# A change to a kernel

A Trainium2 kernel in raw Bass. Each change is traced through the code before it is run; then its result is given, and at the end why.

## The inputs

The reference program's inputs, by name, type and shape:

~~~text
x: float32 [64, 128, 128]
ctx_1024: float32 [64, 120, 128]
L0_xattn_Wq: float32 [128, 128]
L0_xattn_bq: float32 [128]
L0_xattn_Wk: float32 [128, 128]
L0_xattn_bk: float32 [128]
L0_xattn_Wv: float32 [128, 128]
L0_xattn_bv: float32 [128]
L0_ffn_router_w: float32 [8, 128]
L0_ffn_actor_w1: float32 [50, 128]
L0_ffn_actor_b1: float32 [50]
L0_ffn_actor_w2: float32 [6, 50]
L0_ffn_actor_b2: float32 [6]
L0_ffn_gate_w: float32 [8, 336, 128]
L0_ffn_up_w: float32 [8, 336, 128]
L0_ffn_down_w: float32 [8, 128, 336]
~~~

## The kernel

This version passes the check below. Parts that the changes do not touch are left out, as marked.

~~~python
from contextlib import ExitStack
import numpy as np
import concourse.bass as bass
from concourse import mybir
F32 = mybir.dt.float32
F16 = mybir.dt.float16
U32 = mybir.dt.uint32
ALU = mybir.AluOpType
ACT = mybir.ActivationFunctionType
AX = mybir.AxisListType
P = 128
BATCHES, CTX = 64, 120
BB = 4
NT = BB * P
NC = BB * CTX
BLOCKS = BATCHES // BB
EXPERTS, HIDDEN = 8, 336
ROWS = P // EXPERTS
TILES = HIDDEN // ROWS
ALL = BLOCKS * TILES
ACTOR, KMAX = 50, 6
EPS = 1e-5
GELU_C, GELU_A = 0.7978845608028654, 0.044715
SCALE = float(P) ** -0.5
TINY = 2.0 ** -126
TANH_TOP = 30.0
# ... lines 27 to 33 stand in the diff
EARLY_GATES, EARLY_UPS, EARLY_SILUS = 5, 3, 3
HALF, LOGITS = 64, KMAX + EXPERTS
W_TOP = (2.0 ** 8, 2.0 ** 8, 2.0 ** 15, 2.0 ** 8)
H_SCALE = 2.0 ** -7
S_SCALE = 256.0
PART = TILES // 3
WEIGHT_PARTS = ((0, 0), (1, 0), (0, 1), (2, 0), (1, 1), (2, 1), (0, 2), (1, 2), (2, 2))
PARTS_BEFORE = ((1, 3, 7), (2, 5, 8), (4, 6, 9))
HIGH_AT = {3: 3, 5: 4, 7: 5, 8: 6, 9: 7, 13: 8}
LOW_AT = {3: 2, 4: 3, 6: 4, 8: 5, 10: 6, 12: 7, 14: 8}
FIRST_DOWN = 5
SKIPPED, LAST_LAG, FIRST_STILL = (10, 16), 5, 15
def program(nc, x, x_t, ctx_t, consts, consts16, gate_t, up_t, down_t, out):
    x_blocks = x.rearrange("(t b p) d -> t p b d", b=BB, p=P)
    out_blocks = out.rearrange("(t b p) d -> t p b d", b=BB, p=P)
    xt_blocks = x_t.rearrange("p (t n) -> t p n", n=NT)
    ctx_blocks = ctx_t.rearrange("p (t n) -> t p n", n=NC)
    row_kept = nc.dram_tensor("row_kept", (1, NT), F32, kind="Internal").ap()
    y_kept = nc.dram_tensor("y_kept", (NT, P), F32, kind="Internal").ap()
    p_kept = nc.dram_tensor("p_kept", (P, NT), F32, kind="Internal").ap()
    with ExitStack() as stack:
        def sb(name, shape, dt=F32):
            return stack.enter_context(nc.sbuf_tensor(name, shape, dt))
        def sem(name):
            return stack.enter_context(nc.semaphore(name))
        bank = [stack.enter_context(nc.psum_tensor(f"bank{k}", [P, 512], F32)) for k in range(8)]
        gate_bank, up_bank, y_bank, x0, x1 = bank[0:2], bank[2:5], bank[5], bank[6], bank[7]
# ... lines 61 to 66 left out
        ident_sb = const(P)
        wq_sb, wk_sb, wv_t, ar_t = (const(n) for n in (P, P, P, HALF))
        bq_col, bk_col, b1_col, is_actor = (const(1) for _ in range(4))
# ... lines 70 to 78 left out
        ones_col = sb("ones_col", [P, 1])
# ... lines 80 to 99 left out
        x_in = [sb(f"x_in{k}", [P, BB, P]) for k in range(2)]
        ctx_in = [sb(f"ctx_in{k}", [P, NC]) for k in range(2)]
        x2_all = sb("x2_all", [P, BLOCKS, BB, P])
# ... lines 103 to 109 left out
        xn_t, xn2_t = sb("xn_t", [P, NT]), sb("xn2_t", [P, NT])
# ... lines 111 to 115 left out
        xt_in, row_bc = sb("xt_in", [P, NT]), sb("row_bc", [P, NT])
        row = sb("row", [P, BB])
        row_bias = sb("row_bias", [P, BB])
        xn_nat, below = x2_all[:, BLOCKS - 2], x2_all[:, BLOCKS - 1].rearrange("p b d -> p (b d)")[:, 0:NC]
        probs = sb("probs", [P, BB, P])
        sums, inv_sum = sb("sums", [P, BB]), sb("inv_sum", [P, BB])
        probs_t = sb("probs_t", [CTX, BB * P])
        xn_hi = [sb(f"xn_hi{k}", [P, NT], F16) for k in range(2)]
        xn_lo = [sb(f"xn_lo{k}", [P, NT], F16) for k in range(2)]
        xn2_hi, xn2_lo = sb("xn2_hi", [P, NT], F16), sb("xn2_lo", [P, NT], F16)
# ... lines 126 to 142 left out
        score_t = sb("score_t", [2 * EXPERTS, NT], F16)
        score_bc = [sb(f"score_bc{k}", [P, NT]) for k in range(2)]
        spread_hi, spread_lo = sb("spread_hi", [P, NT], F16), sb("spread_lo", [P, NT], F16)
        unit_hi, unit_lo = sb("unit_hi", [P, NT], F16), sb("unit_lo", [P, NT], F16)
        silu = [sb(f"silu{k}", [P, NT]) for k in range(RING)]
        weighted = [sb(f"weighted{k}", [P, NT]) for k in range(RING)]
        hid_hi = [sb(f"hid_hi{k}", [P, NT], F16) for k in range(HRING)]
        hid_lo = [sb(f"hid_lo{k}", [P, NT], F16) for k in range(HRING)]
        y_sb, y_tok = sb("y_sb", [P, NT]), sb("y_tok", [P, NT])
        out_sb = [sb(f"out_sb{k}", [P, BB, P]) for k in range(2)]
        consts_in, consts16_in = sem("consts_in"), sem("consts16_in")
        weights_in = [sem(f"weights_in{n}") for n in range(9)]
        x_loaded = [sem(f"x_loaded{k}") for k in range(2)]
        xt_loaded, row_stored, row_in = sem("xt_loaded"), sem("row_stored"), sem("row_in")
        ctx_loaded = [sem(f"ctx_loaded{k}") for k in range(2)]
        setup_act, setup_pool, setup_dve = sem("setup_act"), sem("setup_pool"), sem("setup_dve")
        w_stat, w_sum_ready, w_max_ready, w_turned, w_top_ready, w_spread, w_chain, w_mul_ready, y_scale_ready = (
            sem(n) for n in ("w_stat", "w_sum_ready", "w_max_ready", "w_turned", "w_top_ready", "w_spread", "w_chain",
                             "w_mul_ready", "y_scale_ready"))
        w_hi_done, w_lo_done, warm_ready = [sem(f"w_hi_done{n}") for n in range(9)], sem("w_lo_done"), sem("warm_ready")
        ln1_stats, ln1_mv, ln1_ve, ln1_less, ln1_rstd, ln1_std, ln1_shift, xn_ready = (
            sem(n) for n in ("ln1_stats", "ln1_mv", "ln1_ve", "ln1_less", "ln1_rstd", "ln1_std", "ln1_shift", "xn_ready"))
        wq_chain, key_done, key_ready = sem("wq_chain"), sem("key_done"), sem("key_ready")
        t1_done, xnt_ready, kp_done, kt_ready, vp_done, v_ready = (
            sem(n) for n in ("t1_done", "xnt_ready", "kp_done", "kt_ready", "vp_done", "v_ready"))
        v_raw_ready, v_early_ready = sem("v_raw_ready"), sem("v_early_ready")
        ctx_early_in = {n: sem(f"ctx_early_in{n}") for n in EARLY[:2]}
        e_done, top_ready, below_ready, exp_done, sum_ready, inv_ready, pt_done, ptt_ready, o_done, x2_ready = (
            sem(n) for n in ("e_done", "top_ready", "below_ready", "exp_done", "sum_ready", "inv_ready", "pt_done",
                             "ptt_ready", "o_done", "x2_ready"))
        ln2_stats, ln2_mv, ln2_ve, ln2_less, ln2_rstd, ln2_shift, xn2_ready, t2_done, xn2t_ready = (
            sem(n) for n in ("ln2_stats", "ln2_mv", "ln2_ve", "ln2_less", "ln2_rstd", "ln2_shift", "xn2_ready",
                             "t2_done", "xn2t_ready"))
        hi_ready, lo_ready = sem("hi_ready"), sem("lo_ready")
        ar_top_ready, ar_hi_ready, ar_ready = sem("ar_top_ready"), sem("ar_hi_ready"), sem("ar_ready")
        halves_in = [sem(f"halves_in{k}") for k in range(2)]
        ah_done, a_ready, sq_ready, arg_ready, tanh_ready, gelu_ready, al_done, al_ready = (
            sem(n) for n in ("ah_done", "a_ready", "sq_ready", "arg_ready", "tanh_ready", "gelu_ready", "al_done",
                             "al_ready"))
        rmax_ready, rless_ready, rexp_ready, psum_ready, pinv_ready, prob_ready, apart_ready, ahead_ready = (
            sem(n) for n in ("rmax_ready", "rless_ready", "rexp_ready", "psum_ready", "pinv_ready",
                             "prob_ready", "apart_ready", "ahead_ready"))
        almax_ready, alfar_ready, cand_ready, kmin_ready, rank_ready, over_ready, score_ready = (
            sem(n) for n in ("almax_ready", "alfar_ready", "cand_ready", "kmin_ready", "rank_ready", "over_ready",
                             "score_ready"))
        s16hi_ready, s16_ready, st_done, st_ready, bc_done, bc_ready = (
            sem(n) for n in ("s16hi_ready", "s16_ready", "st_done", "st_ready", "bc_done", "bc_ready"))
        spread_hi_ready, score_up_ready, spread_lo_ready, units_in, rows_ready = (
            sem(n) for n in ("spread_hi_ready", "score_up_ready", "spread_lo_ready", "units_in", "rows_ready"))
        gate_done, up_done, silu_ready, weighted_ready, hid_ready, hid_hi_ready, hid_lo_ready, down_done = (
            sem(n) for n in ("gate_done", "up_done", "silu_ready", "weighted_ready", "hid_ready", "hid_hi_ready",
                             "hid_lo_ready", "down_done"))
# ... lines 195 to 200 stand in the diff
        def wait(eng, s, value):
            if not isinstance(value, int) or value > 0:
                eng.wait_ge(s, value)
        def is_block(n):
            return not isinstance(n, int) or 0 <= n < BLOCKS
        def is_tile(n):
            return not isinstance(n, int) or 0 <= n < ALL
        def upto(n):
            return min(n + 1, BLOCKS) if isinstance(n, int) else n + 1
        def late(t):
            return 1 if isinstance(t, int) and t == 0 else 0
        def gate_last(t, j):
            return isinstance(t, int) and t < LOOP_FIRST and j == 12 + late(t)
        def begun(t, j, early):
            return isinstance(t, int) and t == 0 and j < early
# ... lines 216 to 244 left out
        def weight_part(n):
            k, c = WEIGHT_PARTS[n]
            return k, slice(c * PART * P, (c + 1) * PART * P)
# ... lines 248 to 257 left out
        def _(sp):
            def load_x(n, par):
                wait(sp, x2_ready, n - 1)
                sp.dma_start(x_in[par][:], x_blocks[n]).then_inc(x_loaded[par], 16)
            def load_xt(n):
                wait(sp, xnt_ready, n)
                sp.dma_start(xt_in[:], xt_blocks[n]).then_inc(xt_loaded, 16)
            def spread_row(n):
# ... lines 266 to 269 left out
                wait(sp, xnt_ready, n)
                sp.dma_start(row_bc[:], row_kept.broadcast_to([P, NT])).then_inc(row_in, 16)
# ... lines 272 to 277 left out
            def load_weights(k, w):
                for c in range(3):
                    cols = slice(c * PART * P, (c + 1) * PART * P)
                    sp.dma_start(raw[k][:, cols], w[:, cols]).then_inc(weights_in[3 * k + c], 16)
# ... lines 282 to 295 left out
            def turned(dst, src):
                return sp.dma_start(dst[:].rearrange("p (b n) -> p b n", b=BB), src[:], transpose=True)
            def move_probs(n):
# ... lines 299 to 301 left out
                for q in range(4):
                    lo, hi = 32 * q, min(32 * (q + 1), CTX)
                    sp.dma_start(probs_t[lo:hi, :].rearrange("r (b i c) -> r b i c", b=BB, i=4),
# ... lines 305 to 315 left out
            def turn(t, par):
# ... lines 317 to 319 left out
                elif is_block(t - 2):
# ... lines 321 to 323 left out
                if by_dma:
                    turned(xn_hi[1 - par], xn2_hi).then_inc(halves_in[1 - par], 16)
                    sp.wait_ge(lo_ready, t + 2)
                if is_block(t + 3) and not (isinstance(t, int) and t == 0):
                    sp.dma_start(x_in[1 - par][:], x_blocks[t + 3]).then_inc(x_loaded[1 - par], 16)
# ... lines 329 to 342 left out
                    sp.wait_ge(spread_lo_ready, t + 1)
                if is_block(t + 4) and not is_early(t + 4) and not is_ahead(t + 4):
                    sp.dma_start(ctx_in[par][:], ctx_blocks[t + 4]).then_inc(ctx_loaded[par], 16)
                if is_block(t + 1):
                    turned(unit_hi, spread_hi).then_inc(units_in, 16)
                    turned(unit_lo, spread_lo).then_inc(units_in, 16)
            turns(sp, turn)
            sp.wait_ge(half_ready, 1)
            sp.dma_start(out_blocks[BLOCKS - 1][:, 0:2], out_sb[1][:, 0:2]).then_inc(stored[1], 16)
            sp.wait_ge(out_ready, BLOCKS)
            sp.dma_start(out_blocks[BLOCKS - 1][:, 2:BB], out_sb[1][:, 2:BB]).then_inc(stored[1], 16)
            sp.wait_ge(stored[0], 16 * (BLOCKS // 2))
            sp.wait_ge(stored[1], 16 * (BLOCKS // 2 + 1))
        @block.tensor
# ... lines 357 to 377 stand in the diff
            def values(n, par, dst=x0):
                wait_ctx(pe, n, par)
                if dst is x0 and is_early(n):
                    pe.wait_ge(bc_ready, 1)
                elif dst is x0:
                    pe.wait_ge(exp_done, n + 1)
                for b in range(BB):
                    last = mm(dst[0:CTX, b * P:(b + 1) * P], ctx_of(n, par)[:, b * CTX:(b + 1) * CTX], wv_t,
                              start=True, stop=True)
                last.then_inc(vp_done, 1)
            def attend(n, dst=x0):
                if by_squares(n):
                    pe.wait_ge(p_in, 64 * (n - FIRST_SQUARES + 1))
                else:
                    pe.wait_ge(ptt_ready, n + 1)
                if isinstance(n, int) and n in v_early:
                    pe.wait_ge(v_early_ready, n)
                else:
                    pe.wait_ge(v_ready, values_made(n))
# ... lines 397 to 402 stand in the diff
                pe.wait_ge(below_ready, 2)
                for b in range(BB):
                    last = transpose(x0[0:2 * EXPERTS, :].bitcast(F16)[:, b * P:(b + 1) * P], score16[:, b, :],
                                     ident16_sb)
                last.then_inc(st_done, 1)
            def score_broadcast(n):
# ... lines 409 to 420 stand in the diff
                pe.wait_ge(xn2t_ready, n + 1)
                for odd in range(2):
                    tokens = xn2_t[:].rearrange("p (h s n) -> p s h n", h=2, s=2)[:, odd]
                    last = mm(x1[odd * HALF:(odd + 1) * HALF, 0:2 * P].rearrange("p (h n) -> p h n", h=2), ar_t, tokens,
                              start=True, stop=True)
                last.then_inc(ah_done, 1)
            def actor_router_split(n, par):
                pe.wait_ge(halves_in[par], 16 * (n - par))
                if isinstance(n, int) and n == 2:
                    pe.wait_ge(ar_ready, 1)
                wait(pe, kt_ready, upto(n + 1))
                pe.wait_ge(kmin_ready, n)
                for w, x, first, final in ((ar_hi, xn_lo, True, False), (ar_lo, xn_hi, False, False),
                                           (ar_hi, xn_hi, False, True)):
                    for odd in range(2):
                        tokens = x[par][:].rearrange("p (h s n) -> p s h n", h=2, s=2)[:, odd]
                        last = mm(x1[odd * HALF:(odd + 1) * HALF, 0:2 * P].rearrange("p (h n) -> p h n", h=2), w[:],
                                  tokens, start=first, stop=final)
                last.then_inc(ah_done, 1)
            def probs_transposes(n, dst=x1):
                pe.wait_ge(exp_done, n + 1)
                if dst is x1:
# ... lines 443 to 447 left out
                for b in range(BB):
                    last = transpose(dst[0:CTX, b * P:(b + 1) * P], probs[:, b, 0:CTX], ident_sb)
                last.then_inc(pt_done, 1)
            def logits(n):
                pe.wait_ge(gelu_ready, n + 1)
                for h in range(2):
                    last = mm(x1[:, 2 * h * LOGITS:2 * (h + 1) * LOGITS], a_gelu2[:, h * P:(h + 1) * P], logits_sb,
                              start=True, stop=True)
                last.then_inc(al_done, 1)
            def last_transposes():
                pe.wait_ge(y_ready, BLOCKS)
                for b in range(BB):
                    last = transpose(y_bank[:, b * P:(b + 1) * P], y_sb[:, b * P:(b + 1) * P], ident_sb)
                last.then_inc(yt_done, 1)
            def keys(n, par, dst=x1):
                wait_ctx(pe, n, par)
                if is_ahead(n):
                    pe.wait_ge(v_raw_ready, 4)
                elif dst is x1 and not is_early(n):
                    wait(pe, kmin_ready, n - 1)
                if isinstance(n, int) and n == 0:
                    pe.wait_ge(key_ready, 2)
                mm(dst[:, 0:NC], key_t[:], ctx_of(n, par), start=True, stop=True).then_inc(kp_done, 1)
            def split_product(dst, w, tile, hi, lo, start, stop):
                cols = slice(tile * P, (tile + 1) * P)
                mm(dst, w_hi[w][:, cols], lo, start=start, stop=False)
                mm(dst, w_lo[w][:, cols], hi, start=False, stop=False)
                return mm(dst, w_hi[w][:, cols], hi, start=False, stop=stop)
            def weights_turned(i, lo, hi):
# ... lines 477 to 479 left out
                else:
                    pe.wait_ge(x2_ready, 2)
                transpose((gate_bank[0], y_bank)[i][0:hi - lo, 0:P], w_max[:, lo:hi], ident_sb).then_inc(w_turned, 1)
            def weights_spread(i, lo, hi):
                pe.wait_ge(w_top_ready, 2 * i + 2)
                mm((gate_bank[0], y_bank)[i][:, P:P + hi - lo], w_one[0:hi - lo, :], w_top[0:hi - lo, 2 * i:2 * i + 2],
                   start=True, stop=True).then_inc(w_spread, 1)
            def gate(t, par, j):
# ... lines 488 to 495 left out
                elif j == 0:
# ... lines 497 to 500 left out
                split_product(gate_bank[(par + j) % G_BANKS][:], 0, j, xn_hi[par][:], xn_lo[par][:], True, True)\
                    .then_inc(gate_done, 1)
            def up(t, par, j):
# ... lines 504 to 512 left out
                split_product(up_bank[j % U_BANKS][:], 1, j, xn_hi[par][:], xn_lo[par][:], True, True)\
# ... lines 514 to 525 left out
            def down_still(j):
                n = TILES * (BLOCKS - 1) + j
                cols = slice(j * P, (j + 1) * P)
                hi, lo = hid_hi[j % HRING], hid_lo[j % HRING]
                if j == FIRST_STILL:
                    pe.wait_ge(silu_ready, ALL)
                    pe.wait_ge(x2_ready, BLOCKS)
                    pe.wait_ge(kmin_ready, BLOCKS)
                pe.wait_ge(hid_lo_ready, n + 1)
                for b in range(BB):
                    tokens, dst = slice(b * P, (b + 1) * P), still_bank[b][:, 0:P]
                    mm(dst, lo[:, tokens], w_hi[2][:, cols], start=j == FIRST_STILL, stop=False)
                    mm(dst, hi[:, tokens], w_lo[2][:, cols], start=False, stop=False)
                    last = mm(dst, hi[:, tokens], w_hi[2][:, cols], start=False, stop=j == TILES - 1)
# ... lines 540 to 543 left out
            def turn(t, par):
                nxt = 1 - par
                for j in range(TILES):
                    if isinstance(t, int) and t == 0 and j == 1:
                        values(5, 1, x0)
                        weights_turned(1, 2, 4)
                    if isinstance(t, int) and t == 0 and j == 4:
                        weights_spread(1, 2, 4)
                        keys(KEYS_AHEAD, 0, x0)
                    if j == 5 and by_tensor(t + 1):
                        turn_x2(t + 1)
                    if j == 6 and by_tensor(t + 1):
                        actor_router(t + 1)
                    elif j == 5 and is_block(t + 1) and not by_tensor(t + 1):
# ... lines 558 to 564 left out
                    if j == 12 and is_block(t + 3) and not is_early(t + 3) and not is_ahead(t + 3):
                        keys(t + 3, nxt)
# ... lines 567 to 581 left out
                    elif last_down(t, j) is not None:
# ... lines 583 to 588 left out
                    elif is_last(t) and j >= LAG:
                        pass
                    elif is_tile(TILES * t + j - LAG):
                        if j >= LAG:
                            down(t, par, j - LAG)
                        else:
                            down(t - 1, nxt, j - LAG + TILES)
                    if gate_last(t, j):
                        gate(t, par, j + LEAD)
            pe.wait_ge(warm_ready, 1)
            for _ in range(WARM):
                mm(gate_bank[1][:], xn_hi[1][:, 0:P], xn_hi[1][:], start=True, stop=True)
            pe.wait_ge(consts_in, 16)
            pe.wait_ge(consts16_in, 16)
            key_weights()
            keys(0, 0)
            turn_x(0)
            keys(1, 1, up_bank[1])
            energies(0)
            values(0, 0, up_bank[2])
            values(1, 1, y_bank)
            probs_transposes(0)
            attend(0)
            turn_x(1, up_bank[0])
            keys(2, 0, gate_bank[1])
            energies(1)
            weights_turned(0, 0, 2)
# ... lines 616 to 626 stand in the diff
            logits(0)
            probs_transposes(1, up_bank[1])
            gate(0, 0, 0)
            pe.wait_ge(v_raw_ready, 1)
            values(4, 0, up_bank[2])
            gate(0, 0, 1)
            gate(0, 0, 2)
            score_transposes(0)
            pe.wait_ge(kmin_ready, 1)
            keys(5, 1, x1)
            score_broadcast(0)
            attend(1, y_bank)
            up(0, 0, 0)
            up(0, 0, 1)
# ... lines 641 to 645 left out
        def _(act):
            af = nc.scalar.activation
            def weight_high(n):
                k, cols = weight_part(n)
                act.wait_ge(w_mul_ready, 1 if k < 2 else 2)
                af(w_hi[k][:, cols], raw[k][:, cols], ACT.Copy, scale=w_mul[:, k:k + 1]).then_inc(w_hi_done[n], 1)
            def weight_sums(n):
                k, c = divmod(n, 3)
                cols = slice(c * PART * P, (c + 1) * PART * P)
                act.wait_ge(weights_in[n], 16)
                af(w_hi[k][:, cols], raw[k][:, cols], ACT.Square if k == 1 else ACT.Abs, accum_out=w_abs[:, k, c:c + 1])\
                    .then_inc(w_sum_ready, 1)
            def norm1(n, par, lo, hi):
                act.wait_ge(ln1_shift, n + 1)
                wait(act, t1_done, n)
                for b in range(lo, hi):
                    last = af(xn_nat[:, b, :], x_in[par][:, b, :], ACT.Identity, bias=shift1[:, b:b + 1],
                              scale=rstd1[par][:, b:b + 1])
                if hi == BB:
                    last.then_inc(xn_ready, 1)
            def norm2(n, lo, hi):
                act.wait_ge(ln2_shift, n + 1)
                if isinstance(n, int) and n <= 2:
                    act.wait_ge(t2_done, n)
                else:
                    act.wait_ge(lo_ready, n)
                for b in range(lo, hi):
                    last = af(xn2_nat[:, b, :], x2_all[:, n, b, :], ACT.Identity, bias=shift2[:, b:b + 1],
                              scale=rstd2[:, b:b + 1])
# ... lines 675 to 683 stand in the diff
                wait(act, lo_ready, n)
                af(xn2_t[:], x1[:], ACT.Copy).then_inc(xn2t_ready, 1)
            def x2_high(n, par):
                act.wait_ge(xn2t_ready, n + 1)
                wait(act, up_done, TILES * (n - 1))
                af(xn_hi[par][:], xn2_t[:], ACT.Copy).then_inc(hi_ready, 1)
            def token_high(n):
                act.wait_ge(xn2_ready, n + 1)
                af(xn2_hi[:], xn2_nat[:].rearrange("p b d -> p (b d)"), ACT.Copy).then_inc(hi_ready, 1)
            def actor_high():
                act.wait_ge(w_mul_ready, 2)
                af(ar_hi[:], ar_t, ACT.Copy, scale=w_mul[:, 3:4]).then_inc(ar_hi_ready, 1)
            def keys(n, src=x1):
                act.wait_ge(kp_done, n + 1)
                if is_ahead(n):
                    act.wait_ge(e_done, 2)
                elif not is_early(n):
                    wait(act, e_done, n)
                af(keys_of(n)[:], src[:, 0:NC], ACT.Identity, bias=key_col[:]).then_inc(kt_ready, 1)
            def values(n, src):
                act.wait_ge(vp_done, n + 1)
                af(v_early[n][:], src[0:CTX, :], ACT.Copy).then_inc(v_raw_ready, 1)
            def actor(n):
# ... lines 707 to 710 left out
                af(a_sb[:], x1[:, 0:2 * P], ACT.Identity, bias=b1_col,
                   scale=1.0 if by_tensor(n) else ar_scale[:]).then_inc(a_ready, 1)
            def square(n):
                act.wait_ge(a_ready, n + 1)
                af(x1[:, 0:2 * P], x1[:, 0:2 * P], ACT.Square, bias=b1_root[:],
                   scale=sq_scale[:] if by_tensor(n) else ar_root[:]).then_inc(sq_ready, 1)
            def tanh(n):
                act.wait_ge(arg_ready, n + 1)
                af(x1[:, 0:2 * P], x1[:, 0:2 * P], ACT.Tanh, bias=tanh_bias[:], scale=tanh_scale[:])\
                    .then_inc(tanh_ready, 1)
            def exps_by_batch(n, par):
# ... lines 722 to 725 left out
                for b in range(BB):
                    last = af(probs[:, b, 0:CTX], x0[:, b * CTX:(b + 1) * CTX], ACT.Exp, bias=row_bias[:, b:b + 1],
                              scale=rstd1[par][:, b:b + 1])
                last.then_inc(exp_done, 1)
            def exps(n):
# ... lines 731 to 733 left out
                af(probs[:, :, 0:CTX], below.rearrange("p (b n) -> p b n", b=BB), ACT.Exp).then_inc(exp_done, 1)
            def router_exps(n):
                act.wait_ge(rless_ready, n + 1)
                wait(act, prob_ready, n)
                af(route_exp[:], route_less[:], ACT.Exp).then_inc(rexp_ready, 1)
            def turned_probs(n, src=x1):
                act.wait_ge(pt_done, n + 1)
                wait(act, o_done, n)
                af(probs_t[:], src[0:CTX, :], ACT.Copy).then_inc(ptt_ready, 1)
            def score_copy(n):
                act.wait_ge(st_done, n + 1)
                wait(act, bc_done, n)
                af(score_t[:], x0[0:2 * EXPERTS, :].bitcast(F16)[:, 0:NT], ACT.Copy).then_inc(st_ready, 1)
            def score_spread(n, par):
                act.wait_ge(bc_done, n + 1)
                wait(act, weighted_ready, TILES * (n - 1))
                af(score_bc[par][:], x0[:], ACT.Copy).then_inc(bc_ready, 1)
            def spread_high(n):
                act.wait_ge(score_ready, n + 1)
                wait(act, units_in, 32 * (n - 1))
                af(spread_hi[:].rearrange("p (b e r) -> p b e r", b=BB, e=EXPERTS),
                   score[:].unsqueeze(3).broadcast_to([P, BB, EXPERTS, ROWS]), ACT.Copy, scale=S_SCALE)\
                    .then_inc(spread_hi_ready, 1)
            def last_copy():
                act.wait_ge(down_done, TILES * (BLOCKS - 1) + FIRST_STILL)
                act.wait_ge(y_moved, 64 * (BLOCKS - 1))
                af(y_sb[:], y_bank[:], ACT.Copy, scale=y_scale[:, 1:2]).then_inc(y_ready, 1)
            def high(t, j):
# ... lines 762 to 764 left out
                af(hid_hi[j % HRING][:], up_bank[j % U_BANKS][:], ACT.Copy).then_inc(hid_hi_ready, 1)
            def gated(t, par, j):
# ... lines 767 to 769 left out
                af(silu[j % RING][:], gate_bank[(par + j) % G_BANKS][:], ACT.Silu, scale=silu_scale[:])\
                    .then_inc(silu_ready, 1)
            def turn(t, par):
                nxt = 1 - par
                for j in range(TILES):
# ... lines 775 to 786 left out
                    if isinstance(t, int) and t == 0 and j == 1:
                        keys(5)
                    if isinstance(t, int) and t == 0 and j == 2:
                        values(5, x0)
# ... lines 791 to 796 left out
                    if j == 5 and by_tensor(t + 1):
                        keys(KEYS_AHEAD, x0)
# ... lines 799 to 817 left out
                    if j == 19 and is_block(t + 3) and not is_early(t + 3) and not is_ahead(t + 3):
                        keys(t + 3)
# ... lines 820 to 823 left out
                    if j == 0 and is_block(t + 1) and not by_tensor(t + 1):
                        token_high(t + 1)
                    if isinstance(t, int) and t == 0 and j == 15:
                        actor_high()
                    if isinstance(t, int) and t == 0 and j in HIGH_AT:
                        weight_high(HIGH_AT[j])
            act.dma_start(consts_sb[:], consts).then_inc(consts_in, 16)
            act.dma_start(consts16_sb[:], consts16).then_inc(consts16_in, 16)
            act.wait_ge(consts_in, 16)
            nc.scalar.preload_act_table(ACT.Exp)
            act.wait_ge(key_done, 1)
            af(key_t[:], gate_bank[0][:, 0:P], ACT.Copy, scale=SCALE).then_inc(key_ready, 1)
            af(key_col[:], gate_bank[0][:, P:P + 1], ACT.Copy, scale=SCALE).then_inc(key_ready, 1)
            act.wait_ge(key_ready, 2)
            act.wait_ge(setup_dve, 4)
            act.wait_ge(setup_pool, 7)
            keys(0)
            turned_x(0)
            keys(1, up_bank[1])
            norm1(1, 1, 0, 2)
            exps(0)
            norm1(1, 1, 2, BB)
            turned_probs(0)
            weight_sums(3)
            weight_sums(4)
            turned_x(1, up_bank[0])
            weight_sums(5)
            keys(2, gate_bank[1])
# ... lines 852 to 860 stand in the diff
            tanh(0)
            keys(4, up_bank[0])
            exps(1)
            weight_high(1)
            router_exps(0)
            nc.scalar.preload_act_table(ACT.Silu)
            gated(0, 0, 0)
            turned_probs(1, up_bank[1])
            weight_high(2)
            score_copy(0)
            gated(0, 0, 1)
            score_spread(0, 0)
            weight_sums(8)
            gated(0, 0, 2)
            values(4, up_bank[2])
            turns(act, turn)
        @block.gpsimd
        def _(pool):
            g = nc.gpsimd
            g.memset(xn_hi[1][:], 0.0).then_inc(warm_ready, 1)
# ... lines 881 to 884 left out
            g.memset(ones_col[:], 1.0).then_inc(setup_pool, 1)
# ... lines 886 to 892 left out
            def rstd_1(n, par):
# ... lines 894 to 898 left out
                else:
                    wait(pool, xn_ready, n)
                g.tensor_tensor(ve1[:], mv1[:, :, 1], eps_sb[:], ALU.add).then_inc(ln1_ve, 1)
# ... lines 902 to 906 left out
                if by_row:
                    g.tensor_tensor(std1[:], ve1[:], rstd1[par][:], ALU.mult).then_inc(ln1_std, 1)
                    pool.wait_ge(ln1_std, n - 1)
                    g.tensor_tensor(row[:], std1[:], less1[:], ALU.add).then_inc(ln1_shift, 1)
                else:
                    g.tensor_tensor(shift1[:], less1[:], rstd1[par][:], ALU.mult).then_inc(ln1_shift, 1)
            def add_row(n):
# ... lines 914 to 916 left out
                g.tensor_tensor(xn_t[:].rearrange("p (b n) -> p b n", b=BB),
                                xt_in[:].rearrange("p (b n) -> p b n", b=BB),
                                row_bc[:].rearrange("p (n b) -> p b n", b=BB), ALU.add).then_inc(xnt_ready, 1)
            def rstd_2(n):
                pool.wait_ge(ln2_mv, n + 1)
                wait(pool, xn2_ready, n)
                g.tensor_tensor(ve2[:], mv2[:, :, 1], eps_sb[:], ALU.add).then_inc(ln2_ve, 1)
# ... lines 924 to 929 left out
            def value_bias(n):
                pool.wait_ge(v_raw_ready, n - 1)
                g.tensor_tensor(v_early[n][:].rearrange("p (b d) -> p b d", b=BB),
                                v_early[n][:].rearrange("p (b d) -> p b d", b=BB),
                                bv_sb[0:CTX, :].unsqueeze(1).broadcast_to([CTX, BB, P]), ALU.add)\
                    .then_inc(v_early_ready, 1)
            def weight_high(n):
                k, cols = weight_part(n)
                pool.wait_ge(w_mul_ready, 1)
                g.tensor_tensor(w_hi[k][:, cols], raw[k][:, cols], w_mul[:, k:k + 1].broadcast_to([P, PART * P]),
                                ALU.mult).then_inc(w_hi_done[n], 1)
            def x2_low(n, par):
                pool.wait_ge(hi_ready, n + 1)
                g.tensor_tensor(xn_lo[par][:], xn2_t[:], xn_hi[par][:], ALU.subtract).then_inc(lo_ready, 1)
# ... lines 944 to 970 left out
            def score_rows(n, par):
                pool.wait_ge(units_in, 32 * n)
                g.tensor_tensor(score_bc[par][:], unit_hi[:], unit_lo[:], ALU.add).then_inc(rows_ready, 1)
            def weigh(t, par, j):
# ... lines 975 to 977 left out
                elif j == 0:
# ... lines 979 to 1025 left out
        def _(dve):
# ... lines 1027 to 1038 left out
            def weight_top(i, lo, hi):
                top_col, top = w_top_col[0:hi - lo, i:i + 1], w_top[0:hi - lo, 2 * i:2 * i + 2]
                dve.wait_ge(w_turned, i + 1)
                v.tensor_reduce(top_col, (gate_bank[0], y_bank)[i][0:hi - lo, 0:P], AX.X, ALU.max)\
                    .then_inc(w_top_ready, 1)
                dve.wait_ge(w_top_ready, 2 * i + 1)
                v.tensor_scalar(top, ident_sb[0:hi - lo, 0:hi - lo], top_col, None, ALU.mult).then_inc(w_top_ready, 1)
            def gate_up_scales():
                dve.wait_ge(w_spread, 1)
                v.tensor_scalar(w_pow[:], gate_bank[0][:, P:P + 2], 1e-30, None, ALU.max).then_inc(w_chain, 1)
# ... lines 1049 to 1088 left out
            def weight_low(n):
                k, cols = weight_part(n)
                dve.wait_ge(w_hi_done[n], 1)
                v.scalar_tensor_tensor(w_lo[k][:, cols], raw[k][:, cols], w_mul[:, k:k + 1], w_hi[k][:, cols],
                                       ALU.mult, ALU.subtract).then_inc(w_lo_done, 1)
            def stats_1(n, par, lo=0, hi=BB):
                dve.wait_ge(x_loaded[par], 8 * (n - par) + 16)
                wait(dve, ln1_mv, n)
                for b in range(lo, hi):
                    last = v.bn_stats(stats1[:, b, :], x_in[par][:, b, :])
# ... lines 1099 to 1107 left out
            def stats_2_waits(n):
                dve.wait_ge(x2_ready, n + 1)
                wait(dve, ln2_mv, n)
            def stats_2(n):
                for b in range(BB):
                    last = v.bn_stats(stats2[:, b, :], x2_all[:, n, b, :])
                last.then_inc(ln2_stats, 1)
            def aggregate_2_waits(n):
                dve.wait_ge(ln2_stats, n + 1)
                wait(dve, ln2_shift, n)
            def aggregate_2(n):
                for b in range(BB):
                    last = v.bn_aggr(mv2[:, b, :], stats2[:, b, :])
                last.then_inc(ln2_mv, 1)
            def norm1(n, par):
                dve.wait_ge(ln1_rstd, n + 1)
                wait(dve, t1_done, n)
# ... lines 1125 to 1130 stand in the diff
                wait(dve, t2_done, n)
# ... lines 1132 to 1137 stand in the diff
                wait(dve, below_ready, n)
                v.tensor_reduce(row_top[:], src[:, 0:NC].rearrange("p (b n) -> p b n", b=BB), AX.X, ALU.max)\
                    .then_inc(top_ready, 1)
            def row_below(n, src=x0):
                dve.wait_ge(top_ready, n + 1)
                wait(dve, exp_done, n)
                v.tensor_tensor(below.rearrange("p (b n) -> p b n", b=BB),
                                src[:, 0:NC].rearrange("p (b n) -> p b n", b=BB),
                                row_top[:].unsqueeze(2).broadcast_to([P, BB, CTX]), ALU.subtract)\
                    .then_inc(below_ready, 1)
            def row_base(n, par):
                dve.wait_ge(top_ready, n + 1)
                dve.wait_ge(exp_done, n)
                v.scalar_tensor_tensor(row_bias[:], row_top[:], -1.0, rstd1[par][:], ALU.mult, ALU.mult)\
                    .then_inc(below_ready, 1)
            def row_sum(n):
                dve.wait_ge(exp_done, n + 1)
                wait(dve, inv_ready, n)
                v.tensor_reduce(sums[:], probs[:, :, 0:CTX], AX.X, ALU.add).then_inc(sum_ready, 1)
                dve.wait_ge(sum_ready, n + 1)
                wait(dve, x2_ready, n)
                v.reciprocal(inv_sum[:], sums[:]).then_inc(inv_ready, 1)
            def values(n, src=x0):
                dve.wait_ge(vp_done, n + 1)
                if not isinstance(n, int) or n != 1:
                    wait(dve, o_done, n)
                v.tensor_tensor(values_of(n)[:].rearrange("p (b d) -> p b d", b=BB),
                                src[0:CTX, :].rearrange("p (b d) -> p b d", b=BB),
# ... lines 1166 to 1174 stand in the diff
                    last.then_inc(x2_ready, 1)
            all_logits = x1[:, 0:BB * LOGITS].rearrange("p (b n) -> p b n", b=BB)
            actor_part, router_logits = all_logits[:, :, 0:KMAX], all_logits[:, :, KMAX:LOGITS]
            def router_less(n):
                dve.wait_ge(al_done, n + 1)
                wait(dve, rless_ready, n)
                v.tensor_reduce(route_max[:], router_logits, AX.X, ALU.max).then_inc(rmax_ready, 1)
                dve.wait_ge(rmax_ready, n + 1)
                wait(dve, rexp_ready, n)
                v.tensor_tensor(route_less[:], router_logits,
                                route_max[:].unsqueeze(2).broadcast_to([P, BB, EXPERTS]), ALU.subtract)\
                    .then_inc(rless_ready, 1)
            def actor_arg(n):
                dve.wait_ge(sq_ready, n + 1)
                v.scalar_tensor_tensor(x1[:, 0:2 * P], x1[:, 0:2 * P], 1.0, a_sb[:], ALU.add, ALU.mult)\
                    .then_inc(arg_ready, 1)
            def actor_gelu(n):
                dve.wait_ge(tanh_ready, n + 1)
                wait(dve, al_done, n)
                v.scalar_tensor_tensor(a_gelu2[:], x1[:, 0:2 * P], 1.0, a_sb[:], ALU.add, ALU.mult)\
# ... lines 1195 to 1200 left out
            def actor_count(n):
# ... lines 1202 to 1205 left out
                v.scalar_tensor_tensor(actor_part, actor_part, float(EXPERTS),
                                       iota_sb.unsqueeze(1).broadcast_to([P, BB, KMAX]), ALU.mult, ALU.add)\
# ... lines 1208 to 1211 left out
            def router_sum(n):
                dve.wait_ge(rexp_ready, n + 1)
                wait(dve, pinv_ready, n)
                v.tensor_reduce(p_sum[:], route_exp[:], AX.X, ALU.add).then_inc(psum_ready, 1)
# ... lines 1216 to 1224 left out
            def route_rank(n):
                dve.wait_ge(ahead_ready, n + 1)
                wait(dve, over_ready, n)
                v.tensor_reduce(rank[:], ahead[:], AX.X, ALU.add).then_inc(rank_ready, 1)
# ... lines 1229 to 1249 left out
            def result(n, par):
# ... lines 1251 to 1253 left out
                v.scalar_tensor_tensor(out_sb[par][:], y_tok[:].rearrange("p (b d) -> p b d", b=BB), y_scale[:, 1:2],
                                       x2_all[:, n, :, :], ALU.mult, ALU.add).then_inc(out_ready, 1)
            def last_result():
                dve.wait_ge(yt_done, 1)
                dve.wait_ge(stored[1], 16 * (BLOCKS // 2 - 1))
                v.tensor_tensor(out_sb[1][:], y_bank[:].rearrange("p (b d) -> p b d", b=BB), x2_all[:, BLOCKS - 1, :, :],
                                ALU.add).then_inc(first_ready, 1)
            def last_rest():
                dve.wait_ge(first_ready, 1)
                for b in range(BB):
                    dve.wait_ge(batch_done, b + 1)
                    last = v.scalar_tensor_tensor(out_sb[1][:, b, :], still_bank[b][:, 0:P], y_scale[:, 1:2],
                                                  out_sb[1][:, b, :], ALU.mult, ALU.add)
                    if b % 2:
                        last.then_inc(half_ready if b == 1 else out_ready, 1)
            def hidden(t, j):
# ... lines 1270 to 1272 left out
                v.scalar_tensor_tensor(up_bank[j % U_BANKS][:], up_bank[j % U_BANKS][:], h_scale[:],
                                       weighted[j % RING][:], ALU.mult, ALU.mult).then_inc(hid_ready, 1)
            def low(t, j):
                n = TILES * t + j
                dve.wait_ge(hid_hi_ready, n + 1)
                v.tensor_tensor(hid_lo[j % HRING][:], up_bank[j % U_BANKS][:], hid_hi[j % HRING][:], ALU.subtract)\
                    .then_inc(hid_lo_ready, 1)
            def turn(t, par):
                nxt = 1 - par
                for j in range(TILES):
# ... lines 1283 to 1307 left out
                    if j == 15 and is_block(t + 2):
                        residual(t + 2, par, 0, 2)
                    if j == 15 + late(t) and is_block(t + 1):
                        scores(t + 1)
                    if j == 16 and is_block(t + 2):
                        residual(t + 2, par, 2, BB)
# ... lines 1314 to 1361 left out
            v.tensor_reduce(wq_sum[:], wq_sb, AX.X, ALU.add).then_inc(wq_chain, 1)
# ... lines 1363 to 1365 left out
            v.scalar_tensor_tensor(wq_even[:], wq_shift[:].broadcast_to([P, P]), 1.0 / P, wq_sb, ALU.mult, ALU.add)\
# ... lines 1367 to 1369 left out
            v.tensor_scalar(tanh_bias[:], is_actor, -TANH_TOP, TANH_TOP, ALU.mult, ALU.add).then_inc(setup_dve, 1)
            dve.wait_ge(setup_dve, 3)
            v.tensor_tensor(b1_root[:], b1_col, sq_scale[:], ALU.mult).then_inc(setup_dve, 1)
            v.tensor_scalar(bound[:], tri_sb, -TINY, TINY, ALU.mult, ALU.add)
            v.memset(w_one[:], 1.0)
            v.tensor_reduce(w_max[:, 3:4], ar_t, AX.X, ALU.max, apply_absolute_value=True).then_inc(ar_top_ready, 1)
            norm1(0, 0)
            stats_1(1, 1)
            aggregate_1_waits(1)
            aggregate_1(1)
            weight_magnitude(0)
            weight_magnitude(1)
            row_max(0)
            row_below(0)
            values(0, up_bank[2])
            row_sum(0)
            weight_magnitude(2)
            residual(0, 0, 0, BB)
            stats_2_waits(0)
            stats_2(0)
            aggregate_2_waits(0)
            aggregate_2(0)
            weight_tops(0, 0, 2)
            weight_top(0, 0, 2)
            norm2(0)
            gate_up_scales()
            row_max(1)
            row_below(1)
            actor_arg(0)
            stats_1(2, 0, 0, 2)
            actor_gelu(0)
            weight_low(0)
            router_less(0)
            actor_logits(0)
            router_sum(0)
# ... lines 1405 to 1415 left out
            residual(1, 1, 0, BB, y_bank)
# ... lines 1417 to 1471 left out
~~~

## The check

Each version is built for the chip and then run in the instruction-level simulator with its race detector on. The run must end, and the outputs must be finite and agree with the reference within bounds. A version can fail by a data race, a semaphore race, a deadlock, NaN or inf, wrong values, a read of memory that it has not written, or a refusal by the build. The simulator fills memory that was never written with NaN and refuses most reads of bytes that still belong to an earlier tile.

## Change 1, to the kernel above

~~~diff
--- before.py
+++ after.py
@@ -27,7 +27,7 @@
 LEAD, LAG = 2, 3
 LOOP_FIRST, LOOP_END, LAST_TURN = 4, 12, BLOCKS
 G_BANKS, U_BANKS, RING, HRING = 2, 3, 3, 7
-WARM, WARM_LATER = 14, 2
+WARM = 14
 KEYS_AHEAD = 6
 FIRST_SQUARES = LOOP_FIRST + 2
 EARLY = range(2, 6)
@@ -195,6 +195,8 @@
         y_ready, yt_done, out_ready = sem("y_ready"), sem("yt_done"), sem("out_ready")
         y_moved, y_in = sem("y_moved"), sem("y_in")
         squares_ready, p_moved, p_in = sem("squares_ready"), sem("p_moved"), sem("p_in")
+        xn_part, t1_part, xnt_part, o_part, xn2_part = (
+            sem(n) for n in ("xn_part", "t1_part", "xnt_part", "o_part", "xn2_part"))
         first_ready, batch_done, half_ready = sem("first_ready"), sem("batch_done"), sem("half_ready")
         still_bank = (gate_bank[0], gate_bank[1], x0, x1)
         stored = [sem(f"stored{k}") for k in range(2)]
@@ -357,21 +359,31 @@
         def _(pe):
             mm, transpose = nc.tensor.matmul, nc.tensor.transpose
             def turn_x(n, dst=x0):
-                pe.wait_ge(xn_ready, n + 1)
                 for b in range(BB):
+                    if n == 0 and b < BB - 1:
+                        pe.wait_ge(xn_part, b + 1)
+                    elif b in (0, BB - 1):
+                        pe.wait_ge(xn_ready, n + 1)
                     last = transpose(dst[:, b * P:(b + 1) * P], xn_nat[:, b, :], ident_sb)
+                    if n == 0 and b == 1:
+                        last.then_inc(t1_part, 1)
                 last.then_inc(t1_done, 1)
             def key_weights():
                 pe.wait_ge(wq_chain, 3)
                 mm(gate_bank[0][:, 0:P], wk_sb, wq_even[:], start=True, stop=True)
                 mm(gate_bank[0][:, P:P + 1], wq_even[:], bk_col, start=True, stop=True).then_inc(key_done, 1)
             def energies(n, dst=x0):
-                pe.wait_ge(xnt_ready, n + 1)
+                if isinstance(n, int) and n == 0:
+                    pe.wait_ge(xnt_part, 1)
+                else:
+                    pe.wait_ge(xnt_ready, n + 1)
                 pe.wait_ge(kt_ready, n + 1)
                 if isinstance(n, int) and n == 2:
                     pe.wait_ge(kt_ready, KEYS_AHEAD + 1)
                 wait(pe, x2_ready, n)
                 for b in range(BB):
+                    if isinstance(n, int) and n == 0 and b == 2:
+                        pe.wait_ge(xnt_ready, 1)
                     last = mm(dst[:, b * CTX:(b + 1) * CTX], xn_t[:, b * P:(b + 1) * P],
                               keys_of(n)[:, b * CTX:(b + 1) * CTX], start=True, stop=True)
                 last.then_inc(e_done, 1)
@@ -397,6 +409,8 @@
                 for b in range(BB):
                     last = mm(dst[:, b * P:(b + 1) * P], probs_t[:, b * P:(b + 1) * P],
                               values_of(n)[:, b * P:(b + 1) * P], start=True, stop=True)
+                    if isinstance(n, int) and n < 2 and b < BB - 1:
+                        last.then_inc(o_part, 1)
                 last.then_inc(o_done, 1)
             def score_transposes(n):
                 pe.wait_ge(s16_ready, n + 1)
@@ -409,12 +423,15 @@
                 pe.wait_ge(st_ready, n + 1)
                 mm(x0[:], sel_sb, score_t[:], start=True, stop=True).then_inc(bc_done, 1)
             def turn_x2(n):
-                pe.wait_ge(xn2_ready, n + 1)
                 if n == 0:
                     pe.wait_ge(ptt_ready, 1)
                 else:
                     pe.wait_ge(kt_ready, 6)
                 for b in range(BB):
+                    if n == 0 and b < BB - 1:
+                        pe.wait_ge(xn2_part, b + 1)
+                    elif b in (0, BB - 1):
+                        pe.wait_ge(xn2_ready, n + 1)
                     last = transpose(x1[:, b * P:(b + 1) * P], xn2_nat[:, b, :], ident_sb)
                 last.then_inc(t2_done, 1)
             def actor_router(n):
@@ -616,11 +633,9 @@
             pe.wait_ge(v_ready, 1)
             values(2, 0, up_bank[2])
             weights_spread(0, 0, 2)
+            turn_x2(0)
             pe.wait_ge(kt_ready, 3)
             keys(3, 1, gate_bank[1])
-            turn_x2(0)
-            for _ in range(WARM_LATER):
-                mm(up_bank[0][:], xn_hi[1][:, 0:P], xn_hi[1][:], start=True, stop=True)
             actor_router(0)
             values(3, 1, up_bank[1])
             keys(4, 0, up_bank[0])
@@ -675,9 +690,13 @@
                 if hi == BB:
                     last.then_inc(xn2_ready, 1)
             def turned_x(n, src=x0):
+                if n == 0:
+                    act.wait_ge(t1_part, 1)
+                    af(xn_t[:, 0:2 * P], src[:, 0:2 * P], ACT.Identity, bias=ones_col[:]).then_inc(xnt_part, 1)
                 act.wait_ge(t1_done, n + 1)
                 wait(act, e_done, n)
-                af(xn_t[:], src[:], ACT.Identity, bias=ones_col[:]).then_inc(xnt_ready, 1)
+                cols = slice(2 * P if n == 0 else 0, NT)
+                af(xn_t[:, cols], src[:, cols], ACT.Identity, bias=ones_col[:]).then_inc(xnt_ready, 1)
             def turned_x2(n):
                 act.wait_ge(t2_done, n + 1)
                 wait(act, ah_done, n)
@@ -852,9 +871,9 @@
             weight_sums(6)
             weight_sums(7)
             values(2, up_bank[2])
-            keys(3, gate_bank[1])
             turned_x2(0)
             x2_high(0, 0)
+            keys(3, gate_bank[1])
             actor(0)
             square(0)
             values(3, up_bank[1])
@@ -1125,6 +1144,8 @@
                 for b in range(BB):
                     last = v.tensor_scalar(xn_nat[:, b, :], x_in[par][:, b, :], mv1[:, b, 0:1], rstd1[par][:, b:b + 1],
                                            ALU.subtract, ALU.mult)
+                    if b < BB - 1:
+                        last.then_inc(xn_part, 1)
                 last.then_inc(xn_ready, 1)
             def norm2(n):
                 dve.wait_ge(ln2_rstd, n + 1)
@@ -1132,6 +1153,8 @@
                 for b in range(BB):
                     last = v.tensor_scalar(xn2_nat[:, b, :], x2_all[:, n, b, :], mv2[:, b, 0:1], rstd2[:, b:b + 1],
                                            ALU.subtract, ALU.mult)
+                    if b < BB - 1:
+                        last.then_inc(xn2_part, 1)
                 last.then_inc(xn2_ready, 1)
             def row_max(n, src=x0):
                 dve.wait_ge(e_done, n + 1)
@@ -1166,9 +1189,15 @@
                                 bv_sb[0:CTX, :].unsqueeze(1).broadcast_to([CTX, BB, P]), ALU.add)\
                     .then_inc(v_early_ready if isinstance(n, int) and n == 1 else v_ready, 1)
             def residual(n, par, lo, hi, src=x0):
-                dve.wait_ge(o_done, n + 1)
+                by_batch = isinstance(n, int) and n < 2
+                if not by_batch:
+                    dve.wait_ge(o_done, n + 1)
                 dve.wait_ge(inv_ready, n + 1)
                 for b in range(lo, hi):
+                    if by_batch and b < BB - 1:
+                        dve.wait_ge(o_part, (BB - 1) * n + b + 1)
+                    elif by_batch:
+                        dve.wait_ge(o_done, n + 1)
                     last = v.scalar_tensor_tensor(x2_all[:, n, b, :], src[:, b * P:(b + 1) * P], inv_sum[:, b:b + 1],
                                                   x_in[par][:, b, :], ALU.mult, ALU.add)
                 if hi == BB:
~~~

### Trace

1. The hunks, in order.
- Constants: `WARM_LATER` goes.
- Semaphores `xn_part, t1_part, xnt_part, o_part, xn2_part` are added.
- `turn_x`: n == 0 waits batch by batch and increments `t1_part` after b == 1; bank x0.
- `energies`: n == 0 starts on `xnt_part` and waits `xnt_ready` before b == 2; it writes x0 and reads `xn_t`.
- `attend`: n < 2 increments `o_part` after b = 0, 1, 2; banks x0 and y_bank.
- `turn_x2`: per-batch waits on `xn2_part`; bank x1.
- PE head: `turn_x2(0)` moves before `keys(3)`; two warm matmuls on up_bank[0] go.
- `turned_x`: n == 0 splits into columns 0:256 and 256:512.
- ACT head: `keys(3)` moves after `x2_high(0, 0)`.
- DVE `norm1` and `norm2` increment the part semaphores.
- `residual`: n < 2 waits by batch.

2. `xn_part` and `turn_x(0)`. The DVE call `norm1(0, 0)` writes `xn_nat[:, b, :]` and increments 1, 2, 3 for b = 0, 1, 2, then `xn_ready` 1 for b = 3. PE waits `xn_part` 1, 2, 3, then `xn_ready` 1. Each transpose reads only its own batch. For n = 1, b = 0 waits `xn_ready` 2, which ACT's `norm1(1, 1, 2, BB)` gives. Bytes and counts close.

3. `xn2_part`. `norm2(0)` gives 1, 2, 3, then `xn2_ready` 1. `turn_x2(0)` waits 1, 2, 3 and then `xn2_ready` 1. Any later DVE norm2 call can only add to `xn2_part`, and its only waiter is n == 0 with thresholds at most 3. Could a later increment meet this wait? A later norm2 follows `norm2(0)` on the same in-order queue, so its increments come after the first three. Closed.

4. Can the moved head calls deadlock? PE runs `values(2)`, `weights_spread(0)` (`w_top_ready` 2), `turn_x2(0)` (`ptt_ready` 1, xn2 parts), then `keys(3)` (`kt_ready` 3), then `actor_router(0)` (`xn2t_ready` 1). DVE runs `weight_top(0, 0, 2)` and `norm2(0)` before `gate_up_scales`, so neither needs a later PE step. ACT runs `keys(2)`, giving `kt_ready` 3, then `values(2)`, `turned_x2(0)` (`t2_done` 1), `x2_high`, and `keys(3)` (`kp_done` 4). Both queues have transposes first and keys second. No cycle.

5. Bank lifetimes after the moves. x1 before `turn_x2(0)` holds the transposed probabilities, and `ptt_ready` 1 covers ACT's read. gate_bank[1] holds keys 3 until ACT's `keys(3)`. PE's `logits(0)` waits `gelu_ready` 1, which needs ACT's `tanh(0)`, after `keys(3)`; only then does `gate(0, 0, 1)` write that bank. up_bank[0] is taken by `keys(4)`; its former reader `turned_x(1, up_bank[0])` gave `xnt_ready` 2, awaited by `energies(1)`. The removed warm matmuls carried no wait or increment. Closed.

6. `turned_x(0)` bytes. ACT waits `t1_part` 1 and reads x0[:, 0:256], written by b = 0 and 1. It then waits `t1_done` 1 and reads x0[:, 256:512]. `ones_col` is covered by `setup_pool` 7. `energies(0)` for b = 0, 1 reads `xn_t[:, 0:256]`, covered by `xnt_part` 1; b = 2, 3 follow `xnt_ready` 1. Every byte of `xn_t` is written before its read.

7. Does the first ACT half share a bank with the running transposes? `turn_x(0)` has dst=x0, a [P, 512] F32 tensor of 2048 bytes per partition, one bank. After `t1_part` 1, PE goes on with b = 2 and b = 3 into x0[:, 256:384] and x0[:, 384:512]. Those need `xn_part` 3 and `xn_ready` 1, which come from DVE work still in progress. ACT reads x0[:, 0:256] on all 128 partitions after only `t1_part`. Nothing holds PE until that read ends. The bytes are disjoint, but bank and quadrants are the same. The Trainium skill's PSUM page says a TensorE write with a ScalarE read in one bank and quadrant collides even on disjoint columns, and that the guard must be by bank × quadrant. The question stays open as a fault.

8. The next user of x0. PE order is `turn_x(0)`, `keys(1, 1, up_bank[1])`, `energies(0)`. `energies(0)` waits `xnt_part` 1, `kt_ready` 1 and nothing for x2. It writes x0[:, 0:120] and x0[:, 120:240] before it reaches `wait_ge(xnt_ready, 1)` at b == 2. ACT's second half reads x0[:, 256:512] and signals only `xnt_ready`. Columns 240 and 256 leave the bytes apart, but the bank is again shared with no order. The old `xnt_ready` wait covered exactly this.

9. `residual` and `attend`. For n = 0, PE writes x0[:, 0:128] and gives `o_part` 1; DVE waits `o_part` 1 plus `inv_ready` 1 and reads it while PE may write x0[:, 128:256]. `weight_magnitude(2)` stands before it on DVE and may delay it, but gives no order. For n = 1, thresholds are 3 + b + 1 = 4, 5, 6, then `o_done` 2; `attend(0)` leaves 3 and `attend(1)` makes 4 to 6. The counts are right. y_bank is one bank, so DVE's read of batch 0 is unordered with PE's write of batches 1 to 3. This is the same kind of fault.

10. Is same-bank sharing perhaps ordered in the old lines? Formerly `turned_x`, `energies` and `residual` waited for the whole bank through `t1_done`, `xnt_ready` and `o_done`, and `last_rest` reads one bank per batch (`still_bank[b]`). The printed old code thus keeps engines apart by bank at these places; the change gives that up in four.

11. Weighing. Numbers, counts, start order and bytes all hold, so wrong values, NaN and deadlock are unlikely. The remaining faults are unordered accesses of two engines to one PSUM bank: x0 between PE and ACT in `turn_x(0)`/`turned_x(0)`, met first, then `energies(0)`, then the two residuals. The check counts a bank conflict as a data race. Whether its detector reports disjoint columns within a bank on this schedule is the uncertainty. The forecast is a data race on x0.

Verdict before the run: it fails with a data race (chance of passing: 36 in 100).

### Result

The version failed with a data race.

~~~text
PsumBankConflict: PSUM bank conflict (core 0): Activation READ(bank6) and the earlier PE WRITE(bank6) both use PSUM bank 6, partitions 0-31, and nothing orders them: the earlier instruction is PE instruction #21 and engine Activation is only synchronized with PE instructions through #19.
Prior Instruction I-419 :  PE Matmult wait:S[xn_ready]>=1 out=[dt.float32@bank6_set+384:[[512, 128], [1, 128]]] in=[dt.float32@consts_sb_set:[[806, 128], [1, 128]], dt.float32@x2_all_set+7552:[[8192, 128], [1, 128]]] start_tensor_calc=True stop_tensor_calc=True is_transpose=True tile_size=(128, 128) tile_position=(0, 0)  update:S[t1_done]++1
Current Instruction I-3585 : ACT Activation wait:S[t1_part]>=1 out=[dt.float32@xn_t_set:[[512, 128], [1, 256]]] in=[dt.float32@bank6_set:[[512, 128], [1, 256]], dt.float32@ones_col_set:[[1, 128], [1, 1]], 1, 0] func=ActivationFunctionType.Identity  update:S[xnt_part]++1
~~~

## Trying a fix

Step 7 found it: ACT's `t1_part` read in `turned_x(0)` meets PE's batch-3 transpose (`xn_ready`, offset 384) in bank6, x0; ACT is synchronized through #19, the write is #21. Steps 8 and 9 name the same slip. Halves need separate banks; `attend(1)` has no safe spare.

~~~diff
--- before.py
+++ after.py
@@ -365,5 +365,6 @@
                     elif b in (0, BB - 1):
                         pe.wait_ge(xn_ready, n + 1)
-                    last = transpose(dst[:, b * P:(b + 1) * P], xn_nat[:, b, :], ident_sb)
+                    half = up_bank[0] if n == 0 and b > 1 else dst
+                    last = transpose(half[:, b * P:(b + 1) * P], xn_nat[:, b, :], ident_sb)
                     if n == 0 and b == 1:
                         last.then_inc(t1_part, 1)
@@ -408,7 +409,8 @@
                     pe.wait_ge(v_ready, values_made(n))
                 for b in range(BB):
-                    last = mm(dst[:, b * P:(b + 1) * P], probs_t[:, b * P:(b + 1) * P],
+                    half = x1 if isinstance(n, int) and n == 0 and b > 1 else dst
+                    last = mm(half[:, b * P:(b + 1) * P], probs_t[:, b * P:(b + 1) * P],
                               values_of(n)[:, b * P:(b + 1) * P], start=True, stop=True)
-                    if isinstance(n, int) and n < 2 and b < BB - 1:
+                    if isinstance(n, int) and n == 0 and b == 1:
                         last.then_inc(o_part, 1)
                 last.then_inc(o_done, 1)
@@ -697,5 +699,6 @@
                 wait(act, e_done, n)
                 cols = slice(2 * P if n == 0 else 0, NT)
-                af(xn_t[:, cols], src[:, cols], ACT.Identity, bias=ones_col[:]).then_inc(xnt_ready, 1)
+                rest = up_bank[0] if n == 0 else src
+                af(xn_t[:, cols], rest[:, cols], ACT.Identity, bias=ones_col[:]).then_inc(xnt_ready, 1)
             def turned_x2(n):
                 act.wait_ge(t2_done, n + 1)
@@ -1190,14 +1193,15 @@
                     .then_inc(v_early_ready if isinstance(n, int) and n == 1 else v_ready, 1)
             def residual(n, par, lo, hi, src=x0):
-                by_batch = isinstance(n, int) and n < 2
+                by_batch = isinstance(n, int) and n == 0
                 if not by_batch:
                     dve.wait_ge(o_done, n + 1)
                 dve.wait_ge(inv_ready, n + 1)
                 for b in range(lo, hi):
-                    if by_batch and b < BB - 1:
-                        dve.wait_ge(o_part, (BB - 1) * n + b + 1)
+                    if by_batch and b < 2:
+                        dve.wait_ge(o_part, 1)
                     elif by_batch:
                         dve.wait_ge(o_done, n + 1)
-                    last = v.scalar_tensor_tensor(x2_all[:, n, b, :], src[:, b * P:(b + 1) * P], inv_sum[:, b:b + 1],
+                    half = x1 if by_batch and b > 1 else src
+                    last = v.scalar_tensor_tensor(x2_all[:, n, b, :], half[:, b * P:(b + 1) * P], inv_sum[:, b:b + 1],
                                                   x_in[par][:, b, :], ALU.mult, ALU.add)
                 if hi == BB:
~~~

ACT reads x0 while PE fills up_bank[0], and `energies(0)` reuses x0 after `xnt_part`. `turn_x(1)` reuses up_bank[0] after `xnt_ready` 1. For attention, `ptt_ready` frees x1; `x2_ready` 1 in `energies(1)` precedes its next use, `turn_x2(0)`. `residual(1)` again waits `o_done` 2. The counts become one `t1_part` and one `o_part`. The main risk is another conflict exposed by the moved head calls or resting on left-out lines. Chance of passing: 82 in 100.

The patched version passed the check.

The run confirms the patched version in the simulator; it was not run on a chip. The patch cures the shared-bank accesses and keeps early starts for n == 0, but `residual(0)` now starts after batch 1 of `attend(0)` instead of after batch 0, and `residual(1)` gives up its wait by batch. "has no safe spare" is too strong: `ptt_ready` 2 frees up_bank[1], though the following `up(0, 0, 1)` would then also have to follow the residual's read. That the banks are free rests partly on left-out lines.

## Why change 1 failed

The deciding rule is in both the message and the Trainium skill's PSUM page: engines must be kept apart by bank and quadrant, not by bytes. Before the change, `turned_x` read x0 only after `t1_done`, which follows all four transposes. That page measured a TensorE write against a ScalarE read at disjoint columns as an error.

On a chip. A TensorE write and a ScalarE read that overlap in one bank and quadrant raise `PSUM_COLLISION`, and the read mostly returns wrong data. Whether these two would overlap in time was not run.

The trace in hindsight. The forecast was right. Step 7 decided it, with the very pair the message names. The doubt in step 11, whether the detector reports disjoint columns of one bank, is settled: it does.

The further pairs of steps 8 and 9 were not reached by the failing run, and the patched version has none of them. There `energies(0)` still starts on `xnt_part`, but ACT's second half reads up_bank[0]. `residual(0)` reads x0 while PE writes x1, and the second residual again waits for `o_done` 2. Step 6 rested on left-out lines for `setup_pool` 7.

To carry over. When a wait for a whole PSUM result is split into partial ones, check that each of the producer's remaining writes goes to another bank or quadrant than the consumer's early read, or waits for that read; disjoint columns of one bank are not enough.
